# Vector-engine main loop re-pipelined: the low-half split of each hidden tile trails by one step, the last step is folded into the loop, and the PE warm-up is shortened

A Trainium2 kernel in raw Bass, reviewed for correctness before it was run.

## The reference

~~~python
import numpy as np
import jax
import jax.numpy as jnp
def _softmax(x, axis=-1):
    return jax.nn.softmax(x, axis=axis)
def _gelu(x):
    return jax.nn.gelu(x, approximate=True)
def _silu(x):
    return jax.nn.silu(x)
def _sigmoid(x):
    return jax.nn.sigmoid(x)
def _layernorm(x, axis=-1, eps=1e-05):
    m = jnp.mean(x, axis=axis, keepdims=True)
    v = jnp.var(x, axis=axis, keepdims=True)
    return (x - m) / jnp.sqrt(v + eps)
def _scatter_add(tgt, idx, src, axis=0):
    return tgt.at[idx].add(src)
def _segment_sum(src, seg, n):
    return jax.ops.segment_sum(src, seg, n)
kernel_name = 'mk_cond_resid_d4_seqx_r8_9d43b2'
def setup_inputs(seed: int=0):
    np.random.seed(seed)
    _w = jnp.asarray
    def _rec_inputs():
        import jax
        import jax.numpy as jnp
        _rk = jax.random.key(seed)
        x = 7.22e-05 + 1 * jax.random.normal(jax.random.fold_in(_rk, 1), (2, 512, 128), jnp.float32)
        _lenS = 512 - jax.random.randint(jax.random.fold_in(_rk, 7), (2,), 0, max(1, 512 // 4) + 1, jnp.int32)
        _lenS2 = 512 - jax.random.randint(jax.random.fold_in(_rk, 8), (2,), 0, max(1, 512 // 4) + 1, jnp.int32)
        cond_8 = -0.104238 + 1.01173 * jax.random.normal(jax.random.fold_in(_rk, 11), (2, 8), jnp.float32)
        return (x, cond_8)
    x, cond_8 = _rec_inputs()
    def _L0_cond_setup():
        import jax, jax.numpy as jnp
        import numpy as np
        TOP_K = 2
        NUM_MOE_LAYERS = 12
        def _gemma_mlp(x, gate_w, up_w, down_w):
            g = jnp.einsum('bsh,hi->bsi', x, gate_w)
            u = jnp.einsum('bsh,hi->bsi', x, up_w)
            return jnp.einsum('bsi,ih->bsh', jax.nn.gelu(g, approximate=True) * u, down_w)
        key = jax.random.key(seed)
        ks = jax.random.split(key, 8)
        B, S, H, I, E = (32, 32, 128, 512, 8)
        std = 0.02
        return {'x': jax.random.normal(ks[0], (B, S, H), jnp.float32), 'router_logits': jax.random.normal(ks[1], (B, E), jnp.float32), 'skill_gate': jax.random.normal(ks[2], (E, H, I), jnp.float32) * std, 'skill_up': jax.random.normal(ks[3], (E, H, I), jnp.float32) * std, 'skill_down': jax.random.normal(ks[4], (E, I, H), jnp.float32) * std, 'shared_gate': jax.random.normal(ks[5], (H, I), jnp.float32) * std, 'shared_up': jax.random.normal(ks[6], (H, I), jnp.float32) * std, 'shared_down': jax.random.normal(ks[7], (I, H), jnp.float32) * std}
    _L0_cond_all = _L0_cond_setup()
    _L0_cond_in = {k: v for k, v in _L0_cond_all.items() if k in ('skill_gate', 'skill_up', 'skill_down', 'shared_gate', 'shared_up', 'shared_down')}
    del _L0_cond_all
    def _L1_cond_setup():
        import jax, jax.numpy as jnp
        import numpy as np
        R = 16
        ALPHA = 32.0
        SCALING = ALPHA / R
        key = jax.random.key(seed)
        ks = jax.random.split(key, 6)
        B, T, C, O, E = (16, 1500, 128, 128, 8)
        x = jax.random.normal(ks[0], (B, T, C), dtype=jnp.float32)
        w = jax.random.uniform(ks[1], (B, E), dtype=jnp.float32)
        W_base = jax.random.normal(ks[2], (O, C), dtype=jnp.float32) * 0.02
        b_base = jax.random.normal(ks[3], (O,), dtype=jnp.float32) * 0.02
        As = jax.random.normal(ks[4], (E, R, C), dtype=jnp.float32) * 0.02
        Bs = jax.random.normal(ks[5], (E, O, R), dtype=jnp.float32) * 0.02
        return {'x': x, 'w': w, 'W_base': W_base, 'b_base': b_base, 'As': As, 'Bs': Bs}
    _L1_cond_all = _L1_cond_setup()
    _L1_cond_in = {k: v for k, v in _L1_cond_all.items() if k in ('W_base', 'b_base', 'As', 'Bs')}
    del _L1_cond_all
    def _L2_cond_setup():
        import jax, jax.numpy as jnp
        import numpy as np
        key = jax.random.key(seed)
        k1, k2, k3, k4, k5 = jax.random.split(key, 5)
        B, N, T, O, G = (32, 32, 128, 128, 8)
        x = jax.random.normal(k1, (B, N, T), dtype=jnp.float32)
        y = jax.random.uniform(k2, (B, G), dtype=jnp.float32)
        weight = jax.random.normal(k3, (G, O, T), dtype=jnp.float32) * (1.0 / np.sqrt(T))
        mask = jax.random.uniform(k4, (O, T), dtype=jnp.float32)
        bias = jax.random.normal(k5, (O,), dtype=jnp.float32)
        return {'x': x, 'y': y, 'weight': weight, 'mask': mask, 'bias': bias}
    _L2_cond_all = _L2_cond_setup()
    _L2_cond_in = {k: v for k, v in _L2_cond_all.items() if k in ('weight', 'mask', 'bias')}
    del _L2_cond_all
    def _L3_cond_setup():
        import jax, jax.numpy as jnp
        import numpy as np
        B, S, D = (16, 256, 128)
        E, H = (8, 256)
        key = jax.random.key(seed)
        ks = jax.random.split(key, 8)
        scale = 0.02
        x = jax.random.normal(ks[0], (B, S, D), dtype=jnp.float32)
        opcode_onehot = jax.random.uniform(ks[1], (B, E), dtype=jnp.float32)
        W_up = jax.random.normal(ks[2], (E, H, D), dtype=jnp.float32) * scale
        b_up = jnp.zeros((E, H), dtype=jnp.float32)
        W_gate = jax.random.normal(ks[3], (E, H, D), dtype=jnp.float32) * scale
        b_gate = jnp.zeros((E, H), dtype=jnp.float32)
        W_down = jax.random.normal(ks[4], (E, D, H), dtype=jnp.float32) * scale
        b_down = jnp.zeros((E, D), dtype=jnp.float32)
        return {'x': x, 'opcode_onehot': opcode_onehot, 'W_up': W_up, 'b_up': b_up, 'W_gate': W_gate, 'b_gate': b_gate, 'W_down': W_down, 'b_down': b_down}
    _L3_cond_all = _L3_cond_setup()
    _L3_cond_in = {k: v for k, v in _L3_cond_all.items() if k in ('W_up', 'b_up', 'W_gate', 'b_gate', 'W_down', 'b_down')}
    del _L3_cond_all
    return {'x': x, 'cond_8': cond_8, 'L0_cond_skill_gate': _L0_cond_in['skill_gate'], 'L0_cond_skill_up': _L0_cond_in['skill_up'], 'L0_cond_skill_down': _L0_cond_in['skill_down'], 'L0_cond_shared_gate': _L0_cond_in['shared_gate'], 'L0_cond_shared_up': _L0_cond_in['shared_up'], 'L0_cond_shared_down': _L0_cond_in['shared_down'], 'L1_cond_W_base': _L1_cond_in['W_base'], 'L1_cond_b_base': _L1_cond_in['b_base'], 'L1_cond_As': _L1_cond_in['As'], 'L1_cond_Bs': _L1_cond_in['Bs'], 'L2_cond_weight': _L2_cond_in['weight'], 'L2_cond_mask': _L2_cond_in['mask'], 'L2_cond_bias': _L2_cond_in['bias'], 'L3_cond_W_up': _L3_cond_in['W_up'], 'L3_cond_b_up': _L3_cond_in['b_up'], 'L3_cond_W_gate': _L3_cond_in['W_gate'], 'L3_cond_b_gate': _L3_cond_in['b_gate'], 'L3_cond_W_down': _L3_cond_in['W_down'], 'L3_cond_b_down': _L3_cond_in['b_down']}
def reference(x, cond_8, L0_cond_skill_gate, L0_cond_skill_up, L0_cond_skill_down, L0_cond_shared_gate, L0_cond_shared_up, L0_cond_shared_down, L1_cond_W_base, L1_cond_b_base, L1_cond_As, L1_cond_Bs, L2_cond_weight, L2_cond_mask, L2_cond_bias, L3_cond_W_up, L3_cond_b_up, L3_cond_W_gate, L3_cond_b_gate, L3_cond_W_down, L3_cond_b_down):
    import jax
    import jax.numpy as jnp
    def _L0_cond_ref(x, router_logits, skill_gate, skill_up, skill_down, shared_gate, shared_up, shared_down):
        import jax, jax.numpy as jnp
        import numpy as np
        TOP_K = 2
        NUM_MOE_LAYERS = 12
        def _gemma_mlp(x, gate_w, up_w, down_w):
            g = jnp.einsum('bsh,hi->bsi', x, gate_w)
            u = jnp.einsum('bsh,hi->bsi', x, up_w)
            return jnp.einsum('bsi,ih->bsh', jax.nn.gelu(g, approximate=True) * u, down_w)
        B = x.shape[0]
        E = skill_gate.shape[0]
        rw = jax.nn.softmax(router_logits.astype(jnp.float32), axis=-1)
        w, sel = jax.lax.top_k(rw, TOP_K)
        w = w / w.sum(axis=-1, keepdims=True)
        w = w.astype(x.dtype)
        scale = 1.0 / NUM_MOE_LAYERS
        w = scale * w + (1.0 - scale) * jax.lax.stop_gradient(w)
        dense_w = jnp.zeros((B, E), x.dtype).at[jnp.arange(B)[:, None], sel].add(w)
        def step(acc, params):
            g, u, d, we = params
            return (acc + we[:, None, None] * _gemma_mlp(x, g, u, d), None)
        out, _ = jax.lax.scan(step, jnp.zeros_like(x), (skill_gate, skill_up, skill_down, dense_w.T))
        out = out + _gemma_mlp(x, shared_gate, shared_up, shared_down)
        return out
    def _L1_cond_ref(x, w, W_base, b_base, As, Bs):
        import jax, jax.numpy as jnp
        import numpy as np
        R = 16
        ALPHA = 32.0
        SCALING = ALPHA / R
        out = jnp.einsum('btc,oc->bto', x, W_base) + b_base
        h = jnp.einsum('btc,erc->bter', x, As)
        lora = jnp.einsum('bter,eor,be->bto', h, Bs, w)
        return out + lora * SCALING
    def _L2_cond_ref(x, y, weight, mask, bias):
        import jax, jax.numpy as jnp
        import numpy as np
        masked_w = weight * mask[None, :, :]
        w_bot = jnp.einsum('bg,got->bot', y, masked_w)
        return jnp.einsum('bnt,bot->bno', x, w_bot) + bias
    def _L3_cond_ref(x, opcode_onehot, W_up, b_up, W_gate, b_gate, W_down, b_down):
        import jax, jax.numpy as jnp
        import numpy as np
        B, S, D = (16, 256, 128)
        E, H = (8, 256)
        expert = jnp.argmax(opcode_onehot, axis=-1)
        wu, bu = (W_up[expert], b_up[expert])
        wg, bg = (W_gate[expert], b_gate[expert])
        wd, bd = (W_down[expert], b_down[expert])
        up = jnp.einsum('bsd,bhd->bsh', x, wu) + bu[:, None, :]
        gate = jnp.einsum('bsd,bhd->bsh', x, wg) + bg[:, None, :]
        hidden = jax.nn.silu(up) * gate
        out = jnp.einsum('bsh,bdh->bsd', hidden, wd) + bd[:, None, :]
        return out
    x = x + _L0_cond_ref(x, cond_8, L0_cond_skill_gate, L0_cond_skill_up, L0_cond_skill_down, L0_cond_shared_gate, L0_cond_shared_up, L0_cond_shared_down)
    x = x + _L1_cond_ref(x, cond_8, L1_cond_W_base, L1_cond_b_base, L1_cond_As, L1_cond_Bs)
    x = x + _L2_cond_ref(x, cond_8, L2_cond_weight, L2_cond_mask, L2_cond_bias)
    x = x + _L3_cond_ref(x, cond_8, L3_cond_W_up, L3_cond_b_up, L3_cond_W_gate, L3_cond_b_gate, L3_cond_W_down, L3_cond_b_down)
    return x
_drawn_inputs = setup_inputs
def setup_inputs(seed=0):
    import zlib
    import numpy as np
    out = dict(_drawn_inputs(seed))
    spreads = {'L3_cond_b_up': (0.0, 0.8), 'L3_cond_b_gate': (0.0, 0.8), 'L3_cond_b_down': (0.0, 0.8)}
    factors = {'L0_cond_skill_gate': 7.347,
     'L0_cond_skill_up': 7.26,
     'L0_cond_skill_down': 7.227,
     'L0_cond_shared_gate': 5.24,
     'L0_cond_shared_up': 5.127,
     'L0_cond_shared_down': 5.122,
     'L1_cond_b_base': 13.425}
    for name, (base, spread) in spreads.items():
        noise = np.random.default_rng([zlib.crc32(name.encode()), seed]).standard_normal(out[name].shape)
        drawn = base * np.exp(spread * noise) if base else spread * noise
        out[name] = jnp.asarray(drawn.astype(out[name].dtype))
    for name, factor in factors.items():
        out[name] = (out[name] * factor).astype(out[name].dtype)
    return out
~~~

## The kernel before

This version passed the check below.

~~~python
import concourse.bass as bass
from concourse import mybir
from contextlib import ExitStack
def build(nc, x, cond, sk_gate, sk_up, sk_down, sh_gate, sh_up, sh_down, W_base, b_base, As, Bs,
          weight, mask, bias, W_up, b_up, W_gate, b_gate, W_down, b_down, out):
    F32, F32R, U32 = mybir.dt.float32, mybir.dt.float32r, mybir.dt.uint32
    ALU, ACT, AX = mybir.AluOpType, mybir.ActivationFunctionType, mybir.AxisListType
    B, S, D = x.shape
    E, _, I = sk_gate.shape
    R = As.shape[1]
    H = W_up.shape[1]
    P = 128
    J = S // P
    C = I // P
    HC = H // P
    TOP = 2
    LORA_SCALE = 32.0 / R
    ROUTE_SCALE = 1.0 / 12
    assert D == P and E * R == P and E == 8
    BLOCKS = [(0, 0), (0, 1)] + [(1 + TOP * b + k, b) for b in range(B) for k in range(TOP)]
    SETS = 1 + TOP * B
    STEPS = len(BLOCKS) * C
    FIRST_STEPS = (B + TOP) * C
    LAG = 2
    GATE, UP, DOWN = range(3)
    RING = 3
    WARM_BEFORE_X, WARM_AFTER_X = 9, 9
    EXP_STEP = 1
    ROUTE_STEPS = 5
    FOLDS = [P >> k for k in range(1, P.bit_length())]
    MIX = 3
    PREP = MIX + E + 1
    DVE_HI = (1, 2, STEPS - 1)
    PAIR = 2
    OUT_PARTS = B * J // PAIR
    X1_STEP = FIRST_STEPS - 1 + LAG
    ctx = ExitStack()
    with ctx:
        def sb(name, shape, dt=F32):
            return ctx.enter_context(nc.sbuf_tensor(name, shape, dt))
        def ps(name):
            return ctx.enter_context(nc.psum_tensor(name, [P, 512], F32))
        def sem(name):
            return ctx.enter_context(nc.semaphore(name))
        ident = sb("ident", [P, P])
        cond_all = sb("cond_all", [P, B, E])
        top_val = sb("top_val", [P, B, 8])
        top_idx = sb("top_idx", [P, B, 8], U32)
        neg_max = sb("neg_max", [P, B])
        top_exp = sb("top_exp", [P, B, TOP])
        exp_sum = sb("exp_sum", [P, B, 1])
        exp_inv = sb("exp_inv", [P, B, 1])
        w_norm = sb("w_norm", [P, B, TOP])
        w_stop = sb("w_stop", [P, B, TOP])
        w_route = sb("w_route", [P, B, TOP])
        x_tok = sb("x_tok", [P, B, S])
        xT_hi = sb("xT_hi", [P, B, S], F32R)
        xT_lo = sb("xT_lo", [P, B, S], F32R)
        w_raw = sb("w_raw", [P, SETS, 3, I])
        w_hi = sb("w_hi", [P, SETS, 3, I], F32R)
        w_lo = sb("w_lo", [P, SETS, 3, I], F32R)
        gelu = sb("gelu", [P, 2, S])
        hid = sb("hid", [P, RING, S])
        hid_hi = sb("hid_hi", [P, RING, S], F32R)
        hid_lo = sb("hid_lo", [P, RING, S], F32R)
        base_sb = sb("base_sb", [P, P])
        base_id = sb("base_id", [P, P])
        b1_col = sb("b1_col", [P, 1])
        b1_wide = sb("b1_wide", [P, P])
        as_sb = sb("as_sb", [P, P])
        bs_sb = sb("bs_sb", [P, E, R])
        bs_mix = sb("bs_mix", [P, B, E, R])
        bsT = sb("bsT", [P, B, P])
        mix_w = sb("mix_w", [P, E, P])
        mask_sb = sb("mask_sb", [P, P])
        mix_acc = sb("mix_acc", [P, B, P])
        mix_masked = sb("mix_masked", [P, B, P])
        A1T = sb("A1T", [P, B, P])
        A2 = sb("A2", [P, B, P])
        QT = sb("QT", [P, B, P])
        Q_sp = sb("Q_sp", [P, B, 2, P], F32R)
        cb_row = sb("cb_row", [P, B, P])
        upgate_raw = sb("upgate_raw", [P, B, 2 * HC, P])
        down_raw = sb("down_raw", [P, B, P, HC])
        bug_col = sb("bug_col", [P, B, 2, HC])
        row_bias = sb("row_bias", [P, B, 2, P])
        bias_prod = sb("bias_prod", [P, B, 2 * HC, P])
        out_bias = sb("out_bias", [P, B, P])
        upgateT = sb("upgateT", [P, B, 2 * HC * P])
        downT_sp = sb("downT_sp", [P, B, HC, 2, P], F32R)
        R_hi = sb("R_hi", [P, B, 2 * HC * P], F32R)
        R_lo = sb("R_lo", [P, B, 2 * HC * P], F32R)
        ug_bias = sb("ug_bias", [P, B, 2 * HC])
        x1_hi = sb("x1_hi", [P, B, S], F32R)
        x1_lo = sb("x1_lo", [P, B, S], F32R)
        silu = sb("silu", [P, HC, S])
        hid3 = sb("hid3", [P, HC, S])
        hid3_hi = sb("hid3_hi", [P, B, HC, S], F32R)
        hid3_lo = sb("hid3_lo", [P, B, HC, S], F32R)
        corr = sb("corr", [P, OUT_PARTS, PAIR, D])
        result = gelu
        table_scratch = sb("table_scratch", [P, 2])
        gate_ps = [ps("gate_ps0"), ps("gate_ps1")]
        up_ps = [ps("up_ps0"), ps("up_ps1")]
        acc_ps = [ps("acc_ps0"), ps("acc_ps1")]
        work_ps = [ps("work_ps0"), ps("work_ps1")]
        cond_in = sem("cond_in")
        x_in = [sem(f"x_in{b}") for b in range(B)]
        w_in = [[sem(f"w_in{s}_{m}") for m in range(3)] for s in range(SETS)]
        l1_in, l2_in = sem("l1_in"), sem("l2_in")
        l3_in = [sem(f"l3_in{b}") for b in range(B)]
        stored = [sem(f"stored{k}") for k in range(OUT_PARTS)]
        ident_set, ident_ready = sem("ident_set"), sem("ident_ready")
        bs_mix_ready = sem("bs_mix_ready")
        base_ready, b1_wide_ready = sem("base_ready"), sem("b1_wide_ready")
        top_found, neg_max_ready, top_exp_ready = sem("top_found"), sem("neg_max_ready"), sem("top_exp_ready")
        route_step = sem("route_step")
        scratch_ready, tables_loaded = sem("scratch_ready"), sem("tables_loaded")
        xT_ready, xT_hi_ready, xT_lo_ready = sem("xT_ready"), sem("xT_hi_ready"), sem("xT_lo_ready")
        w_hi_ready = [[sem(f"w_hi_ready{s}_{m}") for m in range(3)] for s in range(SETS)]
        w_lo_ready = [[sem(f"w_lo_ready{s}_{m}") for m in range(3)] for s in range(SETS)]
        gate_ready, up_ready, down_done = sem("gate_ready"), sem("up_ready"), sem("down_done")
        gelu_ready, hid_ready = sem("gelu_ready"), sem("hid_ready")
        hid_hi_ready, hid_lo_ready = sem("hid_hi_ready"), sem("hid_lo_ready")
        mix_step, masked_ready = sem("mix_step"), sem("masked_ready")
        prep_mm = sem("prep_mm")
        bsT_ready, A2_ready, A1T_ready = sem("bsT_ready"), sem("A2_ready"), sem("A1T_ready")
        QT_ready, Q_hi_ready, Q_lo_ready = sem("QT_ready"), sem("Q_hi_ready"), sem("Q_lo_ready")
        cb_row_ready, out_bias_ready = sem("cb_row_ready"), sem("out_bias_ready")
        bias_fold = [sem(f"bias_fold{b}") for b in range(B)]
        upgateT_ready = sem("upgateT_ready")
        downT_hi_ready, downT_lo_ready = sem("downT_hi_ready"), sem("downT_lo_ready")
        R_hi_ready, R_lo_ready = sem("R_hi_ready"), sem("R_lo_ready")
        ug_bias_ready = sem("ug_bias_ready")
        x1_hi_ready, x1_lo_ready = sem("x1_hi_ready"), sem("x1_lo_ready")
        up3_ready, gate3_ready = sem("up3_ready"), sem("gate3_ready")
        silu_ready, hid3_ready = sem("silu_ready"), sem("hid3_ready")
        hid3_hi_ready, hid3_lo_ready = sem("hid3_hi_ready"), sem("hid3_lo_ready")
        out_ready, corr_ready, result_ready = sem("out_ready"), sem("corr_ready"), sem("result_ready")
        (ST_BS, ST_A, ST_Q, ST_BIAS, ST_UGT0, ST_UGT1, ST_DNT, ST_R0, ST_R1) = range(9)
        def f32(ap):
            return ap.bitcast(F32)
        def step_parts(n):
            s, b = BLOCKS[n // C]
            return s, b, n % C
        def tail_banks(u, c):
            return {(0, 0): work_ps, (0, 1): (up_ps[0], gate_ps[0]),
                    (1, 0): (acc_ps[1], gate_ps[1]), (1, 1): work_ps}[u, c]
        def out_bank(u, k):
            return ((acc_ps[0], up_ps[1]), (up_ps[0], gate_ps[0]))[u][k][:, :].rearrange("p (j m d) -> p j m d", j=PAIR, m=2)
        block = ctx.enter_context(nc.Block())
        @block.sync
        def _(sp):
            def load_x(b):
                sp.dma_start(x_tok[:, b, :], x[b, :, :].rearrange("(p j) d -> p (j d)", j=J)).then_inc(x_in[b], 16)
            load_x(0)
            sp.dma_start(w_raw[:, 0, GATE, :], sh_gate).then_inc(w_in[0][GATE], 16)
            sp.dma_start(cond_all[:, :, :], cond.rearrange("b e -> (b e)").partition_broadcast(P)).then_inc(cond_in, 16)
            sp.dma_start(w_raw[:, 0, UP, :], sh_up).then_inc(w_in[0][UP], 16)
            load_x(1)
            sp.dma_start(w_raw[:, 0, DOWN, :].rearrange("p (c h) -> p c h", c=C),
                         sh_down.rearrange("(c p) h -> p c h", p=P)).then_inc(w_in[0][DOWN], 16)
            def load_expert(s, e):
                one = bass.ds(e, 1)
                for m, w in ((GATE, sk_gate), (UP, sk_up)):
                    sp.dma_start(w_raw[:, s, m, :], w[one, :, :].rearrange("e h i -> h (e i)")).then_inc(w_in[s][m], 16)
                sp.dma_start(w_raw[:, s, DOWN, :].rearrange("p (c h) -> p c h", c=C),
                             sk_down[one, :, :].rearrange("e (c p) h -> p (e c) h", p=P)).then_inc(w_in[s][DOWN], 16)
            def load_l3(b, e):
                one = bass.ds(e, 1)
                for m, w in ((0, W_up), (1, W_gate)):
                    sp.dma_start(upgate_raw[:, b, m * HC:(m + 1) * HC, :],
                                 w[one, :, :].rearrange("e (p c) d -> p (e c) d", c=HC)).then_inc(l3_in[b], 16)
                sp.dma_start(down_raw[:, b, :, :],
                             W_down[one, :, :].rearrange("e d (p c) -> d (e p) c", c=HC)).then_inc(l3_in[b], 16)
                for m, v in ((0, b_up), (1, b_gate)):
                    sp.dma_start(bug_col[:, b, m, :],
                                 v[one, :].rearrange("e (p c) -> p (e c)", c=HC)).then_inc(l3_in[b], 16)
                sp.dma_start(row_bias[:, b, 1, :],
                             b_down[one, :].rearrange("e d -> (e d)").partition_broadcast(P)).then_inc(l3_in[b], 16)
            sp.wait_ge(top_found, B)
            first = [sp.value_load(top_idx[0:1, b, 0:1], min_val=0, max_val=E - 1) for b in range(B)]
            second = [sp.value_load(top_idx[0:1, b, 1:2], min_val=0, max_val=E - 1) for b in range(B)]
            load_expert(1, first[0])
            with nc.allow_non_contiguous_dma(reason="128 single values"):
                sp.dma_start(b1_col[:, :], b_base.rearrange("(o a) -> o a", a=1)).then_inc(l1_in, 16)
            sp.dma_start(as_sb[:, :], As.rearrange("e r c -> (e r) c")).then_inc(l1_in, 16)
            sp.dma_start(bs_sb[:, :, :], Bs.rearrange("e o r -> o e r")).then_inc(l1_in, 16)
            sp.dma_start(base_sb[:, :], W_base).then_inc(l1_in, 16)
            sp.dma_start(mix_w[:, :, :], weight.rearrange("g o t -> o g t")).then_inc(l2_in, 16)
            sp.dma_start(mask_sb[:, :], mask).then_inc(l2_in, 16)
            load_expert(2, second[0])
            for b in range(B):
                sp.dma_start(row_bias[:, b, 0, :], bias.partition_broadcast(P)).then_inc(l3_in[b], 16)
                load_l3(b, first[b])
            load_expert(3, first[1])
            load_expert(4, second[1])
            for k in range(OUT_PARTS):
                u, lo = k // PAIR, k % PAIR * PAIR * D
                sp.wait_ge(result_ready, k + 1)
                sp.dma_start(out[u, :, :].rearrange("(p j) d -> p (j d)", j=J)[:, lo:lo + PAIR * D],
                             result[:, u, lo:lo + PAIR * D]).then_inc(stored[k], 16)
            for k in range(OUT_PARTS):
                sp.wait_ge(stored[k], 16)
        @block.gpsimd
        def _(pool):
            nc.gpsimd.memset(ident[:, :], 0.0).then_inc(ident_set, 1)
            pool.wait_ge(ident_set, 1)
            nc.gpsimd.affine_select(out=ident[:, :], in_=ident[:, :], compare_op=ALU.not_equal, fill=1.0, base=0,
                                    pattern=[[-1, P]], channel_multiplier=1).then_inc(ident_ready, 1)
            def split_weight(s, m):
                pool.wait_ge(w_hi_ready[s][m], 1)
                nc.gpsimd.tensor_tensor(w_lo[:, s, m, :], w_raw[:, s, m, :], f32(w_hi[:, s, m, :]),
                                        ALU.subtract).then_inc(w_lo_ready[s][m], 1)
            for m in range(3):
                split_weight(1, m)
            pool.wait_ge(l1_in, 16 * 4)
            pool.wait_ge(cond_in, 16)
            for b in range(B):
                nc.gpsimd.tensor_tensor(bs_mix[:, b, :, :], bs_sb[:, :, :],
                                        cond_all[:, b, :].unsqueeze(2).to_broadcast([P, E, R]),
                                        ALU.mult).then_inc(bs_mix_ready, 1)
            nc.gpsimd.tensor_tensor(base_id[:, :], base_sb[:, :], ident[:, :], ALU.add).then_inc(base_ready, 1)
            nc.gpsimd.tensor_copy(b1_wide[:, :], b1_col[:, 0:1].to_broadcast([P, P])).then_inc(b1_wide_ready, 1)
            for m in range(3):
                split_weight(2, m)
            for s in range(3, SETS):
                for m in range(3):
                    split_weight(s, m)
            pool.wait_ge(cb_row_ready, 1)
            for b in range(B):
                pool.wait_ge(l3_in[b], 16 * 7)
                nc.gpsimd.tensor_tensor(bias_prod[:, b, :, :], upgate_raw[:, b, :, :],
                                        cb_row[:, b, :].unsqueeze(1).to_broadcast([P, 2 * HC, P]),
                                        ALU.mult).then_inc(bias_fold[b], 1)
                nc.gpsimd.tensor_tensor(out_bias[:, b, :], cb_row[:, b, :], row_bias[:, b, 1, :],
                                        ALU.add).then_inc(out_bias_ready, 1)
            for fold, half in enumerate(FOLDS):
                for b in range(B):
                    pool.wait_ge(bias_fold[b], fold + 1)
                    nc.gpsimd.tensor_tensor(bias_prod[:, b, :, 0:half], bias_prod[:, b, :, 0:half],
                                            bias_prod[:, b, :, half:2 * half], ALU.add).then_inc(bias_fold[b], 1)
            for b in range(B):
                pool.wait_ge(bias_fold[b], len(FOLDS) + 1)
                nc.gpsimd.tensor_tensor(ug_bias[:, b, :], bias_prod[:, b, :, 0], bug_col[:, b, :, :].rearrange("p m c -> p (m c)"),
                                        ALU.add).then_inc(ug_bias_ready, 1)
            pool.wait_ge(hid3_hi_ready, HC + 1)
            nc.gpsimd.tensor_tensor(hid3_lo[:, 1, 0, :], hid3[:, 0, :], f32(hid3_hi[:, 1, 0, :]),
                                    ALU.subtract).then_inc(hid3_lo_ready, 1)
        @block.scalar
        def _(act):
            def route_exp():
                act.wait_ge(neg_max_ready, 1)
                for b in range(B):
                    nc.scalar.activation(top_exp[:, b, :], top_val[:, b, 0:TOP], ACT.Exp,
                                         bias=neg_max[:, b:b + 1]).then_inc(top_exp_ready, 1)
            def split_x(b):
                act.wait_ge(xT_ready, b + 1)
                nc.scalar.activation(xT_hi[:, b, :], acc_ps[b][:, :], ACT.Copy).then_inc(xT_hi_ready, 1)
            def split_weight(s, m):
                act.wait_ge(w_in[s][m], 16)
                nc.scalar.activation(w_hi[:, s, m, :], w_raw[:, s, m, :], ACT.Copy).then_inc(w_hi_ready[s][m], 1)
            act.wait_ge(scratch_ready, 1)
            nc.scalar.activation(table_scratch[:, 1:2], table_scratch[:, 0:1], ACT.Gelu_apprx_tanh).then_inc(tables_loaded, 1)
            split_x(0)
            split_weight(0, UP)
            def prepare(n):
                if n == EXP_STEP:
                    route_exp()
                k = n - EXP_STEP - 2
                if 0 <= k < 3 * (SETS - 1):
                    split_weight(1 + k // 3, k % 3)
                if n == PREP + ST_BS:
                    act.wait_ge(prep_mm, ST_BS + 1)
                    nc.scalar.activation(bsT[:, :, :], work_ps[0][:, 0:B * P], ACT.Copy, scale=LORA_SCALE).then_inc(bsT_ready, 1)
            def leave_work_banks(n):
                if n == PREP + ST_Q:
                    act.wait_ge(prep_mm, ST_Q + 1)
                    nc.scalar.activation(QT[:, :, :], work_ps[0][:, 0:B * P], ACT.Copy).then_inc(QT_ready, 1)
                    nc.scalar.activation(Q_sp[:, :, 0, :], work_ps[0][:, B * P:2 * B * P].rearrange("p (b d) -> p b d", b=B),
                                         ACT.Copy).then_inc(Q_hi_ready, 1)
                for b in range(B):
                    if n == PREP + ST_UGT0 + b:
                        act.wait_ge(prep_mm, ST_UGT0 + b + 1)
                        nc.scalar.activation(upgateT[:, b, :], work_ps[b][:, :], ACT.Copy).then_inc(upgateT_ready, 1)
                if n == PREP + ST_DNT:
                    act.wait_ge(prep_mm, ST_DNT + 1)
                    nc.scalar.activation(downT_sp[:, :, :, 0, :], work_ps[0][:, :].rearrange("p (b c d) -> p b c d", b=B, c=HC),
                                         ACT.Copy).then_inc(downT_hi_ready, 1)
                for b in range(B):
                    if n == PREP + ST_R0 + b:
                        act.wait_ge(prep_mm, ST_R0 + b + 1)
                        nc.scalar.activation(R_hi[:, b, :], work_ps[1 - b][:, :], ACT.Copy).then_inc(R_hi_ready, 1)
            def split_x1(u):
                if u == 0:
                    act.wait_ge(down_done, FIRST_STEPS)
                else:
                    act.wait_ge(down_done, STEPS)
                nc.scalar.activation(x1_hi[:, u, :], acc_ps[u][:, :], ACT.Copy).then_inc(x1_hi_ready, 1)
            def tail_silu(u, c):
                act.wait_ge(up3_ready, HC * u + c + 1)
                if (u, c) == (0, 0):
                    act.wait_ge(ug_bias_ready, B)
                if u:
                    act.wait_ge(hid3_ready, c + 1)
                nc.scalar.activation(silu[:, c, :], tail_banks(u, c)[0][:, :], ACT.Silu,
                                     bias=ug_bias[:, u, c:c + 1]).then_inc(silu_ready, 1)
            def tail_hid_hi(u, c):
                act.wait_ge(hid3_ready, HC * u + c + 1)
                nc.scalar.activation(hid3_hi[:, u, c, :], hid3[:, c, :], ACT.Copy).then_inc(hid3_hi_ready, 1)
            def gelu_gate(n):
                act.wait_ge(gate_ready, n + 1)
                if n >= 2:
                    act.wait_ge(hid_ready, n - 1)
                nc.scalar.activation(gelu[:, n % 2, :], gate_ps[n % 2][:, :], ACT.Gelu_apprx_tanh).then_inc(gelu_ready, 1)
            def hid_high(n):
                act.wait_ge(hid_ready, n + 1)
                if n >= RING:
                    act.wait_ge(down_done, n - RING + 1)
                nc.scalar.activation(hid_hi[:, n % RING, :], hid[:, n % RING, :], ACT.Copy).then_inc(hid_hi_ready, 1)
            for n in range(STEPS):
                if n < STEPS - 1:
                    gelu_gate(n)
                if n == 0:
                    split_weight(0, DOWN)
                    split_x(1)
                prepare(n)
                if n == STEPS - 2:
                    gelu_gate(STEPS - 1)
                if n not in DVE_HI:
                    hid_high(n)
                leave_work_banks(n)
                if n == X1_STEP:
                    split_x1(0)
            act.wait_ge(ug_bias_ready, B)
            nc.scalar.activation(table_scratch[:, 1:2], ug_bias[:, 0, 0:1], ACT.Silu).then_inc(tables_loaded, 1)
            tail_silu(0, 0)
            split_x1(1)
            tail_silu(0, 1)
            tail_hid_hi(0, 1)
            tail_silu(1, 0)
            tail_silu(1, 1)
            tail_hid_hi(1, 1)
        @block.vector
        def _(dve):
            nc.vector.memset(table_scratch[:, 0:1], 0.0).then_inc(scratch_ready, 1)
            def route_weights(step):
                if step == 0:
                    dve.wait_ge(top_exp_ready, B)
                    op = nc.vector.tensor_tensor(exp_sum[:, :, :], top_exp[:, :, 0:1], top_exp[:, :, 1:2], ALU.add)
                else:
                    dve.wait_ge(route_step, B + step)
                if step == 1:
                    op = nc.vector.reciprocal(exp_inv[:, :, :], exp_sum[:, :, :])
                if step == 2:
                    op = nc.vector.tensor_tensor(w_norm[:, :, :], top_exp[:, :, :], exp_inv[:, :, :].to_broadcast([P, B, TOP]), ALU.mult)
                if step == 3:
                    op = nc.vector.tensor_scalar(w_stop[:, :, :], w_norm[:, :, :], 1.0 - ROUTE_SCALE, None, ALU.mult)
                if step == 4:
                    op = nc.vector.scalar_tensor_tensor(w_route[:, :, :], w_norm[:, :, :], ROUTE_SCALE, w_stop[:, :, :],
                                                        ALU.mult, ALU.add)
                op.then_inc(route_step, 1)
            def split_x(b):
                dve.wait_ge(xT_hi_ready, b + 1)
                nc.vector.tensor_tensor(xT_lo[:, b, :], acc_ps[b][:, :], f32(xT_hi[:, b, :]),
                                        ALU.subtract).then_inc(xT_lo_ready, 1)
            def split_shared(m, lo, hi):
                dve.wait_ge(w_hi_ready[0][m], 1 if lo == 0 or m != GATE else 2)
                nc.vector.tensor_tensor(w_lo[:, 0, m, lo:hi], w_raw[:, 0, m, lo:hi], f32(w_hi[:, 0, m, lo:hi]),
                                        ALU.subtract).then_inc(w_lo_ready[0][m], 1)
            dve.wait_ge(w_in[0][GATE], 16)
            nc.vector.tensor_copy(w_hi[:, 0, GATE, 0:P], w_raw[:, 0, GATE, 0:P]).then_inc(w_hi_ready[0][GATE], 1)
            split_shared(GATE, 0, P)
            dve.wait_ge(cond_in, 16)
            for b in range(B):
                nc.vector.max(top_val[:, b, :], cond_all[:, b, :]).then_inc(route_step, 1)
            dve.wait_ge(route_step, B)
            for b in range(B):
                nc.vector.max_index(top_idx[:, b, :], top_val[:, b, :], cond_all[:, b, :]).then_inc(top_found, 1)
            nc.vector.tensor_scalar(neg_max[:, :], top_val[:, :, 0], -1.0, None, ALU.mult).then_inc(neg_max_ready, 1)
            split_x(0)
            split_shared(UP, 0, P)
            nc.vector.tensor_copy(w_hi[:, 0, GATE, P:I], w_raw[:, 0, GATE, P:I]).then_inc(w_hi_ready[0][GATE], 1)
            split_shared(GATE, P, I)
            split_shared(UP, P, I)
            def mix(g):
                for b in range(B):
                    y = cond_all[:, b, g:g + 1]
                    if g == 0:
                        dve.wait_ge(l2_in, 16 * 2)
                        op = nc.vector.tensor_scalar(mix_acc[:, b, :], mix_w[:, g, :], y, None, ALU.mult)
                    else:
                        dve.wait_ge(mix_step, B * (g - 1) + b + 1)
                        op = nc.vector.scalar_tensor_tensor(mix_acc[:, b, :], mix_w[:, g, :], y, mix_acc[:, b, :],
                                                            ALU.mult, ALU.add)
                    op.then_inc(mix_step, 1)
            def prepare(n):
                if 0 <= n - EXP_STEP - 1 < ROUTE_STEPS:
                    route_weights(n - EXP_STEP - 1)
                if MIX <= n < MIX + E:
                    mix(n - MIX)
                if n == MIX + E:
                    dve.wait_ge(mix_step, B * E)
                    nc.vector.tensor_tensor(mix_masked[:, :, :], mix_acc[:, :, :],
                                            mask_sb[:, :].unsqueeze(1).to_broadcast([P, B, P]),
                                            ALU.mult).then_inc(masked_ready, 1)
            def leave_work_banks(n):
                if n == PREP + ST_A:
                    dve.wait_ge(prep_mm, ST_A + 1)
                    nc.vector.tensor_tensor(A2[:, :, :], work_ps[0][:, B * P:2 * B * P].rearrange("p (b o) -> p b o", b=B),
                                            ident[:, :].unsqueeze(1).to_broadcast([P, B, P]),
                                            ALU.add).then_inc(A2_ready, 1)
                    dve.wait_ge(base_ready, 1)
                    nc.vector.tensor_tensor(A1T[:, :, :], work_ps[1][:, 0:B * P].rearrange("p (b c) -> p b c", b=B),
                                            base_id[:, :].unsqueeze(1).to_broadcast([P, B, P]),
                                            ALU.add).then_inc(A1T_ready, 1)
                if n == PREP + ST_Q:
                    dve.wait_ge(Q_hi_ready, 1)
                    nc.vector.tensor_tensor(Q_sp[:, :, 1, :], work_ps[0][:, B * P:2 * B * P].rearrange("p (b d) -> p b d", b=B),
                                            f32(Q_sp[:, :, 0, :]), ALU.subtract).then_inc(Q_lo_ready, 1)
                if n == PREP + ST_BIAS:
                    dve.wait_ge(prep_mm, ST_BIAS + 1)
                    dve.wait_ge(l3_in[0], 16 * 7)
                    nc.vector.tensor_tensor(cb_row[:, :, :], work_ps[1][:, 0:B * P].rearrange("p (b d) -> p b d", b=B),
                                            row_bias[:, 0:1, 0, :].to_broadcast([P, B, P]), ALU.add).then_inc(cb_row_ready, 1)
                if n == PREP + ST_DNT:
                    dve.wait_ge(downT_hi_ready, 1)
                    for b in range(B):
                        nc.vector.tensor_tensor(downT_sp[:, b, :, 1, :],
                                                work_ps[0][:, b * HC * P:(b + 1) * HC * P].rearrange("p (c d) -> p c d", c=HC),
                                                f32(downT_sp[:, b, :, 0, :]), ALU.subtract).then_inc(downT_lo_ready, 1)
                for b in range(B):
                    if n == PREP + ST_R0 + b:
                        dve.wait_ge(R_hi_ready, b + 1)
                        nc.vector.tensor_tensor(R_lo[:, b, :], work_ps[1 - b][:, :], f32(R_hi[:, b, :]),
                                                ALU.subtract).then_inc(R_lo_ready, 1)
            def hid_high(n):
                dve.wait_ge(hid_ready, n + 1)
                if n >= RING:
                    dve.wait_ge(down_done, n - RING + 1)
                nc.vector.tensor_copy(hid_hi[:, n % RING, :], hid[:, n % RING, :]).then_inc(hid_hi_ready, 1)
            def hid_low(n):
                dve.wait_ge(hid_hi_ready, n + 1)
                if n >= RING:
                    dve.wait_ge(down_done, n - RING + 1)
                nc.vector.tensor_tensor(hid_lo[:, n % RING, :], hid[:, n % RING, :], f32(hid_hi[:, n % RING, :]),
                                        ALU.subtract).then_inc(hid_lo_ready, 1)
            def split_x1(u):
                dve.wait_ge(x1_hi_ready, u + 1)
                nc.vector.tensor_tensor(x1_lo[:, u, :], acc_ps[u][:, :], f32(x1_hi[:, u, :]),
                                        ALU.subtract).then_inc(x1_lo_ready, 1)
            def tail_hid(u, c):
                dve.wait_ge(gate3_ready, HC * u + c + 1)
                dve.wait_ge(silu_ready, HC * u + c + 1)
                if u:
                    dve.wait_ge(hid3_lo_ready, c + 1)
                nc.vector.scalar_tensor_tensor(hid3[:, c, :], tail_banks(u, c)[1][:, :],
                                               ug_bias[:, u, HC + c:HC + c + 1], silu[:, c, :],
                                               ALU.add, ALU.mult).then_inc(hid3_ready, 1)
            def tail_hid_hi(u, c):
                dve.wait_ge(hid3_ready, HC * u + c + 1)
                nc.vector.tensor_copy(hid3_hi[:, u, c, :], hid3[:, c, :]).then_inc(hid3_hi_ready, 1)
            def tail_hid_lo(u, c):
                dve.wait_ge(hid3_hi_ready, HC * u + c + 1)
                if (u, c) == (1, 1):
                    dve.wait_ge(hid3_lo_ready, HC + 1)
                nc.vector.tensor_tensor(hid3_lo[:, u, c, :], hid3[:, c, :], f32(hid3_hi[:, u, c, :]),
                                        ALU.subtract).then_inc(hid3_lo_ready, 1)
            def tail_low_order(k):
                dve.wait_ge(out_ready, k + 1)
                if k == 0:
                    dve.wait_ge(out_bias_ready, B)
                u = k // PAIR
                nc.vector.tensor_tensor(corr[:, k, :, :], out_bank(u, k % PAIR)[:, :, 1, :],
                                        out_bias[:, u, :].unsqueeze(1).to_broadcast([P, PAIR, D]),
                                        ALU.add).then_inc(corr_ready, 1)
            def tail_result(k):
                dve.wait_ge(corr_ready, k + 1)
                u, cols = k // PAIR, slice(k % PAIR * PAIR * D, (k % PAIR + 1) * PAIR * D)
                nc.vector.tensor_tensor(result[:, u, cols].rearrange("p (j d) -> p j d", d=D),
                                        out_bank(u, k % PAIR)[:, :, 0, :], corr[:, k, :, :],
                                        ALU.add).then_inc(result_ready, 1)
            def hidden(n):
                s, b, c = step_parts(n)
                dve.wait_ge(gelu_ready, n + 1)
                dve.wait_ge(up_ready, n + 1)
                if s == 0:
                    op = nc.vector.tensor_tensor(hid[:, n % RING, :], up_ps[n % 2][:, :], gelu[:, n % 2, :], ALU.mult)
                else:
                    k = (s - 1) % TOP
                    if n == B * C:
                        dve.wait_ge(route_step, B + ROUTE_STEPS)
                    op = nc.vector.scalar_tensor_tensor(hid[:, n % RING, :], up_ps[n % 2][:, :], w_route[:, b, k:k + 1],
                                                        gelu[:, n % 2, :], ALU.mult, ALU.mult)
                op.then_inc(hid_ready, 1)
            for n in range(STEPS - 1):
                hidden(n)
                if n == 0:
                    split_shared(DOWN, 0, I)
                    split_x(1)
                if n in DVE_HI:
                    hid_high(n)
                prepare(n)
                if n < PREP + ST_Q:
                    leave_work_banks(n)
                if n == STEPS - 2:
                    hidden(STEPS - 1)
                hid_low(n)
                if n >= PREP + ST_Q:
                    leave_work_banks(n)
                if n == X1_STEP:
                    split_x1(0)
            hid_high(STEPS - 1)
            hid_low(STEPS - 1)
            tail_hid(0, 0)
            tail_hid_hi(0, 0)
            tail_hid_lo(0, 0)
            split_x1(1)
            tail_hid(0, 1)
            tail_hid_lo(0, 1)
            tail_hid(1, 0)
            tail_hid_hi(1, 0)
            tail_hid(1, 1)
            tail_low_order(0)
            tail_low_order(1)
            tail_hid_lo(1, 1)
            tail_result(0)
            tail_result(1)
            tail_low_order(2)
            tail_low_order(3)
            tail_result(2)
            tail_result(3)
        @block.tensor
        def _(pe):
            def product(dst, w_pair, v_pair, start, stop):
                nc.tensor.matmul(dst, w_pair[0], v_pair[0], start=start, stop=False)
                nc.tensor.matmul(dst, w_pair[1], v_pair[0], start=False, stop=False)
                return nc.tensor.matmul(dst, w_pair[0], v_pair[1], start=False, stop=stop)
            def turn_x(b):
                pe.wait_ge(x_in[b], 16)
                for j in range(J):
                    last = nc.tensor.matmul(acc_ps[b][:, j * P:(j + 1) * P], x_tok[:, b, j * P:(j + 1) * P], ident[:, :],
                                            is_transpose=True, start=j == 0, stop=j == J - 1)
                last.then_inc(xT_ready, 1)
            def hidden(n):
                s, b, c = step_parts(n)
                xT = (xT_hi[:, b, :], xT_lo[:, b, :])
                cols = slice(c * P, (c + 1) * P)
                for m, banks, read, done in ((GATE, gate_ps, gelu_ready, gate_ready), (UP, up_ps, hid_ready, up_ready)):
                    dst, w = banks[n % 2][:, :], (w_hi[:, s, m, cols], w_lo[:, s, m, cols])
                    parts = 1 if s or c == 0 else 2
                    if n >= 2:
                        pe.wait_ge(read, n - 1)
                    if c < 2:
                        pe.wait_ge(w_hi_ready[s][m], parts if m == GATE else 1)
                    nc.tensor.matmul(dst, w[0], xT[0], start=True, stop=False)
                    if c < 2:
                        pe.wait_ge(w_lo_ready[s][m], parts)
                    nc.tensor.matmul(dst, w[1], xT[0], start=False, stop=False)
                    if c == 0 and s == 0:
                        pe.wait_ge(xT_lo_ready, b + 1)
                    nc.tensor.matmul(dst, w[0], xT[1], start=False, stop=True).then_inc(done, 1)
            def down(n):
                s, b, c = step_parts(n)
                cols = slice(c * P, (c + 1) * P)
                if c == 0:
                    pe.wait_ge(w_hi_ready[s][DOWN], 1)
                    pe.wait_ge(w_lo_ready[s][DOWN], 1)
                if n in (0, C):
                    pe.wait_ge(xT_lo_ready, b + 1)
                closes = n + 1 in (FIRST_STEPS, STEPS)
                w_h, w_l = w_hi[:, s, DOWN, cols], w_lo[:, s, DOWN, cols]
                pe.wait_ge(hid_hi_ready, n + 1)
                nc.tensor.matmul(acc_ps[b][:, :], w_h, hid_hi[:, n % RING, :], start=False, stop=False,
                                 skip_group_check=True)
                nc.tensor.matmul(acc_ps[b][:, :], w_l, hid_hi[:, n % RING, :], start=False, stop=False,
                                 skip_group_check=True)
                pe.wait_ge(hid_lo_ready, n + 1)
                nc.tensor.matmul(acc_ps[b][:, :], w_h, hid_lo[:, n % RING, :], start=False,
                                 stop=closes, skip_group_check=True).then_inc(down_done, 1)
            def prepare(n):
                if n == PREP + ST_BS:
                    pe.wait_ge(l1_in, 16 * 4)
                    pe.wait_ge(bs_mix_ready, B)
                    for b in range(B):
                        last = nc.tensor.transpose(work_ps[0][:, b * P:(b + 1) * P],
                                                   bs_mix[:, b, :, :].rearrange("o e r -> o (e r)"), ident[:, :])
                    last.then_inc(prep_mm, 1)
                if n == PREP + ST_A:
                    pe.wait_ge(bsT_ready, 1)
                    for b in range(B):
                        nc.tensor.matmul(work_ps[1][:, b * P:(b + 1) * P], bsT[:, b, :], as_sb[:, :], start=True, stop=True)
                    pe.wait_ge(masked_ready, 1)
                    for b in range(B):
                        last = nc.tensor.transpose(work_ps[0][:, (B + b) * P:(B + b + 1) * P], mix_masked[:, b, :], ident[:, :])
                    last.then_inc(prep_mm, 1)
                if n == PREP + ST_Q:
                    pe.wait_ge(A2_ready, 1)
                    pe.wait_ge(A1T_ready, 1)
                    for b in range(B):
                        nc.tensor.matmul(work_ps[0][:, b * P:(b + 1) * P], A2[:, b, :], A1T[:, b, :], start=True, stop=True)
                    for b in range(B):
                        last = nc.tensor.matmul(work_ps[0][:, (B + b) * P:(B + b + 1) * P], A1T[:, b, :], A2[:, b, :],
                                                start=True, stop=True)
                    last.then_inc(prep_mm, 1)
                if n == PREP + ST_BIAS:
                    pe.wait_ge(b1_wide_ready, 1)
                    nc.tensor.matmul(work_ps[1][:, 0:B * P], b1_wide[:, :], A2[:, :, :].rearrange("p b d -> p (b d)"),
                                     start=True, stop=True).then_inc(prep_mm, 1)
                if n in (PREP + ST_UGT0, PREP + ST_UGT1):
                    b = n - PREP - ST_UGT0
                    pe.wait_ge(l3_in[b], 16 * 7)
                    if b == 0:
                        pe.wait_ge(QT_ready, 1)
                        pe.wait_ge(Q_lo_ready, 1)
                    else:
                        pe.wait_ge(cb_row_ready, 1)
                    for k in range(2 * HC):
                        last = nc.tensor.transpose(work_ps[b][:, k * P:(k + 1) * P], upgate_raw[:, b, k, :], ident[:, :])
                    last.then_inc(prep_mm, 1)
                if n == PREP + ST_DNT:
                    pe.wait_ge(upgateT_ready, 1)
                    for b in range(B):
                        for c in range(HC):
                            k = b * HC + c
                            last = nc.tensor.transpose(work_ps[0][:, k * P:(k + 1) * P], down_raw[:, b, :, c], ident[:, :])
                    last.then_inc(prep_mm, 1)
                if n in (PREP + ST_R0, PREP + ST_R1):
                    b = n - PREP - ST_R0
                    pe.wait_ge(upgateT_ready, B)
                    if b == 1:
                        pe.wait_ge(downT_lo_ready, B)
                    nc.tensor.matmul(work_ps[1 - b][:, :], QT[:, b, :], upgateT[:, b, :], start=True,
                                     stop=True).then_inc(prep_mm, 1)
            def tail_up_gate(u, c):
                up, gate = tail_banks(u, c)
                x1 = (x1_hi[:, u, :], x1_lo[:, u, :])
                if c == 0:
                    pe.wait_ge(x1_hi_ready, u + 1)
                    pe.wait_ge(x1_lo_ready, u + 1)
                if (u, c) == (0, 0):
                    pe.wait_ge(R_lo_ready, B)
                if (u, c) == (0, 1):
                    pe.wait_ge(gelu_ready, STEPS - 1)
                    pe.wait_ge(hid_ready, STEPS - 1)
                if (u, c) == (1, 0):
                    pe.wait_ge(gelu_ready, STEPS)
                if (u, c) == (1, 1):
                    pe.wait_ge(hid3_ready, 1)
                for dst, k, done in ((up, c, up3_ready), (gate, HC + c, gate3_ready)):
                    cols = slice(k * P, (k + 1) * P)
                    product(dst[:, :], (R_hi[:, u, cols], R_lo[:, u, cols]), x1, True, True).then_inc(done, 1)
            def out_tiles(u, v_hi, v_lo, w_sp, start, stop, ready=None):
                for j in range(J):
                    k, first, last = j // PAIR, j % PAIR == 0, j % PAIR == PAIR - 1
                    tile, cols = out_bank(u, k)[:, j % PAIR, :, :], slice(j * P, (j + 1) * P)
                    nc.tensor.matmul(tile, v_hi[:, cols], w_sp, start=start and first, stop=False)
                    mm = nc.tensor.matmul(tile[:, 1, :], v_lo[:, cols], w_sp[:, 0, :], start=False, stop=stop and last)
                    if ready and last:
                        mm.then_inc(ready, 1)
            def tail_residual(u):
                if u == 0:
                    pe.wait_ge(Q_lo_ready, 1)
                    pe.wait_ge(x1_lo_ready, 1)
                    pe.wait_ge(hid_ready, STEPS)
                else:
                    pe.wait_ge(hid3_ready, 2)
                out_tiles(u, x1_hi[:, u, :], x1_lo[:, u, :], Q_sp[:, u, :, :], True, False)
            def tail_down(u, c):
                pe.wait_ge(hid3_hi_ready, HC * u + c + 1)
                pe.wait_ge(hid3_lo_ready, HC * u + c + 1)
                if (u, c) == (0, 0):
                    pe.wait_ge(downT_lo_ready, B)
                end = c == HC - 1
                out_tiles(u, hid3_hi[:, u, c, :], hid3_lo[:, u, c, :], downT_sp[:, u, c, :, :], False, end,
                          out_ready if end else None)
            def warm_up(count):
                for _ in range(count):
                    nc.tensor.transpose(gate_ps[1][:, 0:P], ident[:, :], ident[:, :])
            pe.wait_ge(ident_ready, 1)
            warm_up(WARM_BEFORE_X)
            turn_x(0)
            warm_up(WARM_AFTER_X)
            pe.wait_ge(xT_hi_ready, 1)
            for n in range(STEPS):
                hidden(n)
                if n == 0:
                    turn_x(1)
                if n >= LAG:
                    down(n - LAG)
                prepare(n)
            tail_up_gate(0, 0)
            tail_residual(0)
            down(STEPS - 2)
            down(STEPS - 1)
            tail_up_gate(0, 1)
            tail_down(0, 0)
            tail_up_gate(1, 0)
            tail_up_gate(1, 1)
            tail_down(0, 1)
            tail_residual(1)
            tail_down(1, 0)
            tail_down(1, 1)
_INS = ['x', 'cond_8', 'L0_cond_skill_gate', 'L0_cond_skill_up', 'L0_cond_skill_down', 'L0_cond_shared_gate',
        'L0_cond_shared_up', 'L0_cond_shared_down', 'L1_cond_W_base', 'L1_cond_b_base', 'L1_cond_As', 'L1_cond_Bs',
        'L2_cond_weight', 'L2_cond_mask', 'L2_cond_bias', 'L3_cond_W_up', 'L3_cond_b_up', 'L3_cond_W_gate',
        'L3_cond_b_gate', 'L3_cond_W_down', 'L3_cond_b_down']
def kernel(**inputs):
    import numpy as _np
    import concourse.bacc as _bacc
    from concourse import mybir as _mybir
    from concourse.bass_utils import run_bass_kernel_spmd as _run
    nc = _bacc.Bacc("TRN2", target_bir_lowering=False, num_devices=1)
    arrays, args = {}, []
    for name in _INS:
        a = _np.ascontiguousarray(inputs[name])
        arrays[f"in_{name}_dram"] = a
        args.append(nc.dram_tensor(f"in_{name}_dram", a.shape, _mybir.dt.from_np(a.dtype), kind="ExternalInput").ap())
    out = nc.dram_tensor("out_0_dram", inputs["x"].shape, _mybir.dt.from_np(_np.dtype("float32")), kind="ExternalOutput").ap()
    build(nc, *args, out)
    r = _run(nc, [arrays], core_ids=[0])
    return r.results[0]["out_0_dram"]
~~~

## The change

The Vector engine no longer waits, inside a step, for the Scalar engine's rounding of the same step's hidden tile. It computes `hidden(n)` first and then does `hid_low(n - 1)`, whose high half should already exist, so the gate, up and down products are fed sooner. The special handling of the last step disappears because the loop now runs over all `STEPS`, with `hid_high` for the final step coming from `DVE_HI` and one trailing `hid_low(STEPS - 1)`. The number of dummy PE transposes before and after the first x transpose drops from 9 and 9 to 8 and 4.

~~~diff
--- before.py
+++ after.py
@@ -23,9 +23,9 @@
     FIRST_STEPS = (B + TOP) * C
     LAG = 2
     GATE, UP, DOWN = range(3)
     RING = 3
-    WARM_BEFORE_X, WARM_AFTER_X = 9, 9
+    WARM_BEFORE_X, WARM_AFTER_X = 8, 4
     EXP_STEP = 1
     ROUTE_STEPS = 5
     FOLDS = [P >> k for k in range(1, P.bit_length())]
     MIX = 3
@@ -492,26 +492,24 @@
                         dve.wait_ge(route_step, B + ROUTE_STEPS)
                     op = nc.vector.scalar_tensor_tensor(hid[:, n % RING, :], up_ps[n % 2][:, :], w_route[:, b, k:k + 1],
                                                         gelu[:, n % 2, :], ALU.mult, ALU.mult)
                 op.then_inc(hid_ready, 1)
-            for n in range(STEPS - 1):
+            for n in range(STEPS):
                 hidden(n)
                 if n == 0:
                     split_shared(DOWN, 0, I)
                     split_x(1)
                 if n in DVE_HI:
                     hid_high(n)
-                prepare(n)
                 if n < PREP + ST_Q:
                     leave_work_banks(n)
-                if n == STEPS - 2:
-                    hidden(STEPS - 1)
-                hid_low(n)
+                if n:
+                    hid_low(n - 1)
+                prepare(n)
                 if n >= PREP + ST_Q:
                     leave_work_banks(n)
                 if n == X1_STEP:
                     split_x1(0)
-            hid_high(STEPS - 1)
             hid_low(STEPS - 1)
             tail_hid(0, 0)
             tail_hid_hi(0, 0)
             tail_hid_lo(0, 0)
~~~

## The check

The check is the build for the chip, then a run in the instruction-level simulator with its race detector on. The run must end, and the outputs must be finite and agree with the reference within bounds. The ways it can end:

A. it passes
B. a data race: two accesses to the same memory (SBUF, PSUM or DRAM) that nothing orders, a PSUM bank conflict among them
C. a semaphore race: a wait that different increments can meet, or an increment or clear that is not ordered with a wait and can change what the wait sees
D. deadlock or hang: instructions wait on each other for ever, whether the build finds the cycle, the simulator stops, or the run times out
E. NaN or inf turns up in an output or on the way
F. wrong values: finite, but they differ from the reference by more than the check allows
G. a read of memory that was never written or still holds another tile's data, or an access out of bounds
H. the build refuses the kernel: no space, an operand or instruction that the hardware rules do not allow, or a check of the builder such as low-precision accumulation
I. the chip stops the program with an error

## The review, before the run

The constants are B=2, C=4, STEPS=24, FIRST_STEPS=16, PREP=12, RING=3, LAG=2, X1_STEP=17 and DVE_HI=(1, 2, 23).

**Deadlock.**
- PE trip n runs `hidden(n)`, then `down(n-2)`, which needs `hid_lo_ready >= n-1`. That count comes from `hid_low(n-2)`, now in DVE trip n-1. What DVE trip n-1 needs from PE up to `hid_low(n-2)`, `hidden(n-1)` included, is already issued, so there is no cycle.
- Trip 13: `leave_work_banks` waits for `prep_mm >= 2`. PE reaches it after `down(11)`, which needs `hid_low(11)` from DVE trip 12. Safe.
- Trips 14 to 20: `hid_low(n-1)` precedes the bank evacuation, so `down` is never starved.
- Trip 17: `split_x1(0)` needs `down_done` 16. That is `down(15)`, fed by `hid_low(15)` in trip 16. Safe.
- Trip 22: ACT's early `gelu_gate(23)` needs PE `hidden(23)`, which comes after `down(20)`. `hid_low(20)` is in DVE trip 21. Safe.

**Ring reuse.**
- `hidden(n)` overwrites `hid[n%3]`. Its old readers finish before `down(n-3)`, which PE issues before `hidden(n)`, and DVE waits for that through `up_ready`.
- `hid_hi` and `hid_lo` are guarded by `down_done >= n-2`. Safe.

**Routing and mix.** `w_route` is done in trip 6 and first used in trip 8, behind `route_step >= 7`. `masked_ready` comes in trip 11 and is used in trip 13. Safe.

**Warm-up.** It writes only `gate_ps[1]` on PE, which `hidden(1)` restarts with `start=True`. The count does not matter for correctness.

**Semaphore `hid_hi_ready`.** Two engines increment it: DVE for tiles 1, 2 and 23, ACT for the rest. Every reader takes value n+1 to mean that tiles 0 to n are written. That holds only if increments arrive in tile order across engines.

- Tiles 0 and 1: DVE `hid_high(1)` now precedes `hid_low(0)`. `hidden(1)` waits for `gelu_ready >= 2`, and ACT issues `gelu_gate(1)` after `hid_high(0)`, so the order survives.
- Tiles 2 and 3: ACT `hid_high(3)` waits for `hid_ready >= 4`. DVE `hidden(3)` follows `hid_high(2)` in the same queue. The passing version relied on the same pattern for `hid3_hi_ready` tiles (1,0) and (1,1). Safe.
- Tiles 22 and 23: ACT in trip 22 runs `if n == STEPS - 2: gelu_gate(STEPS - 1)` **before** `hid_high(22)`. So `gelu_ready` = 24 says nothing about `hid_high(22)`.
  - DVE trip 23 runs `hidden(23)`, then `if n in DVE_HI: hid_high(n)`, then `hid_low(22)`.
  - The waits in front of DVE's `hid_high(23)` are `gelu_ready` 24, `up_ready` 24, `hid_ready` 24 (its own) and `down_done` 21 (`down(20)`). None follows ACT's `hid_high(22)`.
  - The counter stands at 22 after tile 21. Its 23rd increment can come from ACT tile 22 or DVE tile 23.
  - Both `hid_low(22)` and PE `down(22)` wait for 23, so either increment can satisfy them. If DVE's comes first, they read `hid_hi[:, 1, :]` before ACT has written it.

The old loop excluded this. `hid_low(22)` waited for 23 first, and `hid_high(STEPS - 1)` followed the loop. The tail shows the same care: `if (u, c) == (1, 1): dve.wait_ge(hid3_lo_ready, HC + 1)`.

In likely timing ACT wins. Its copy starts right after the gelu, while DVE must run a 512-column PSUM product and then a copy. Values would then be right, but the ordering is still missing, and a race detector looks for exactly that. A data race on `hid_hi` slot 1 is the same fault seen from memory. The ambiguous wait is the more direct report.

**Numerics, shapes, dtypes.** No operand changed, and all 24 `hid_low` calls and 24 `hid_high` calls still occur once each.

Least trusted place: DVE trip 23, `hid_high(23)` ahead of `hid_low(22)`.

Chances: A 9%, B 11%, C 75%, D 2%, E 0.5%, F 1%, G 1%, H 0.5%, I 0%.

Forecast: C.

## The result

The version failed with a semaphore race.

~~~text
SemaphoreRace: DVE (I-695) increments semaphore 175:hid_hi_ready from 23 to 24 and is not ordered after PE (I-1198)'s wait for it >= 23, which can be met by Activation (I-444) (incremented it to 23) and also by this update: on hardware the wait may pass after either.
~~~

## The repair

A later version passed the same check. Against the failing version:

~~~diff
--- before.py
+++ after.py
@@ -436,6 +436,7 @@
                                                 ALU.subtract).then_inc(R_lo_ready, 1)
             def hid_high(n):
                 dve.wait_ge(hid_ready, n + 1)
+                dve.wait_ge(hid_hi_ready, n)
                 if n >= RING:
                     dve.wait_ge(down_done, n - RING + 1)
                 nc.vector.tensor_copy(hid_hi[:, n % RING, :], hid[:, n % RING, :]).then_inc(hid_hi_ready, 1)
~~~

## Why

**The shared counter.** `hid_hi_ready` has two incrementing engines. DVE rounds the tiles in `DVE_HI = (1, 2, STEPS - 1)`, which are 1, 2 and 23. ACT rounds the other 21. Readers wait for n + 1 and take it to mean that tile n has been written, so increments must arrive in tile order across both engines.

**What the change removed.** Before it, `hid_low(22)` ran in DVE trip 22, the last trip. It waited with `dve.wait_ge(hid_hi_ready, n + 1)` for 23, and only after the loop came `hid_high(STEPS - 1)`. DVE therefore saw ACT's increment for tile 22 before making its own for tile 23. In the new loop, trip 23 runs `hidden(n)`, then `if n in DVE_HI: hid_high(n)`, and only then `hid_low(n - 1)`. The wait for 23 now comes after the increment it used to guard.

**Nothing else orders the pair.** Before its increment for tile 23, DVE's trip 23 waits for `gelu_ready` 24, `up_ready` 24, `hid_ready` 24 and `down_done` 21.
- ACT raises `gelu_ready` to 24 through `if n == STEPS - 2: gelu_gate(STEPS - 1)`, which stands before its `hid_high(22)`.
- `up_ready` 24 comes from PE `hidden(23)`.
- `hid_ready` 24 is DVE's own.
- `down_done` 21 is `down(20)`, which waits for no hidden tile after tile 20.

None of these follows ACT's `hid_high(22)`.

**The message.** Tiles 0 to 21 bring the counter to 22. In the run, Activation (I-444) made it 23 and DVE (I-695) made it 24. PE's wait for >= 23 is the one in `down(22)`, since `pe.wait_ge(hid_hi_ready, n + 1)` gives 23 only for n = 22. Had DVE been first, its update would have made 22 into 23 and met the same wait. `down(22)` would then have read `hid_hi` slot 1 (22 % 3) with no guarantee that ACT had written tile 22.

**The repair.** DVE's `hid_high` gains `dve.wait_ge(hid_hi_ready, n)`. For n = 23, at most 23 other increments exist: 21 from ACT and two earlier ones from DVE. A value of 23 therefore proves that all of them have happened, ACT's tile 22 included. DVE's update can now only turn 23 into 24, so it can no longer meet the wait for 23. This restores the missing order and cures the fault rather than silencing the check.

It adds no cycle. ACT's `hid_high(22)` stands behind `gelu_gate(23)`, which DVE's `hidden(23)` already waits for. It needs `hid_ready` 23, which DVE's trip 22 supplies, and `down_done` 20, which is `down(19)`, fed by `hid_low(19)` in DVE trip 20.

The same line also acts for tiles 1 and 2. The code already orders those: `gelu_gate(1)` follows ACT's `hid_high(0)`, and DVE does tile 1 before tile 2. The repaired version passed.

**Lines not involved.** The new warm-up counts, the later place of `prepare(n)` and the one-step lag of `hid_low` for tiles before 22 remain in the repaired version, which passed. ACT's early `gelu_gate(STEPS - 1)` is unchanged. It stood in the version that passed too, where the old DVE order covered it.

**Not settled.** A wait only at tile 23, or moving `hid_high(STEPS - 1)` below `hid_low(22)`, should also suffice; not run. DVE's own wait for 23 in `hid_low(22)` had the same ambiguity, but the one message printed names only PE's.

## On a chip

It could: the Trainium skill's "Trainium Architecture — The Big Picture" states that the engines run in parallel and are synchronized only through semaphores, so a DVE increment that overtook ACT's would let `down(22)` multiply whatever slot 1 held, normally tile 19, with no error raised by anything in the code. In the simulated run ACT's increment came first, and nothing shown measures how often a chip would reverse the two.

## The review in hindsight

The forecast of C was right, and the review named the place: DVE trip 23, `hid_high(23)` ahead of `hid_low(22)`. The deciding step was to list every wait in front of DVE's increment and ask of each whether it follows ACT's `hid_high(22)`. The line that settled it was ACT's `if n == STEPS - 2: gelu_gate(STEPS - 1)`, placed before `hid_high(22)`. That is why `gelu_ready` orders tile 1 after tile 0 but cannot order tile 23 after tile 22.

The review also judged that ACT would probably win in time and did not let that count as an ordering. The message bears this out: Activation made the counter 23, and the check still refused the kernel. It put the weight on C over B because the wait itself can be met by either increment, which is what the tool reported. The repaired run agrees with its claims that the other reorderings were safe. No real flaw was found.

## What to carry to other kernels

When two engines increment one counter and readers take its value as a tile number, check at each handover that the later increment is ordered after the earlier one, by a wait and not by queue order alone. When a change moves a wait past an increment on the same engine, ask what else that wait was holding back. Do not infer one engine's progress from a semaphore raised before the step in question in its queue. In the repaired run a wait for the previous count just before the increment restored the order; with such a wait, check that no later increment can supply that count, as none can for tile 23 here.
